# A change to a kernel

A Trainium2 kernel in raw Bass. Each change is traced through the code before it is run; then its result is given, and at the end why.

## The inputs

The reference program's inputs, by name, type and shape:

~~~text
r_dense_features: float32 [512, 128]
ids: int32 [512, 26]
tbl_0: float32 [1000, 128]
tbl_1: float32 [12500, 128]
tbl_2: float32 [1250, 128]
tbl_3: float32 [1000, 128]
tbl_4: float32 [1000, 128]
tbl_5: float32 [1000, 128]
tbl_6: float32 [125000, 128]
tbl_7: float32 [1000, 128]
tbl_8: float32 [1250, 128]
tbl_9: float32 [12500, 128]
tbl_10: float32 [1250, 128]
tbl_11: float32 [1000, 128]
tbl_12: float32 [12500, 128]
tbl_13: float32 [12500, 128]
tbl_14: float32 [12500, 128]
tbl_15: float32 [1000, 128]
tbl_16: float32 [12500, 128]
tbl_17: float32 [1000, 128]
tbl_18: float32 [1000, 128]
tbl_19: float32 [1000, 128]
tbl_20: float32 [12500, 128]
tbl_21: float32 [1000, 128]
tbl_22: float32 [1250, 128]
tbl_23: float32 [1250, 128]
tbl_24: float32 [1250, 128]
tbl_25: float32 [1250, 128]
W_top1: float32 [607, 512]
b_top1: float32 [512]
W_top2: float32 [512, 256]
b_top2: float32 [256]
W_top3: float32 [256, 1]
~~~

## The kernel

This version passes the check below.

~~~python
from contextlib import ExitStack
import concourse.bass as bass
from concourse import mybir
BATCH = 512
FEATURES = 26
DIM = 128
TILE = 128
TILES = BATCH // TILE
HIDDEN1 = 512
HIDDEN2 = 256
SLOT_PITCH = 32
ONEHOT_TABLES = [0, 3, 4, 5, 7, 11, 15, 17, 18, 19, 21]
ONEHOT_ROWS = 1000
ROW_CHUNKS = 8
ROW_PARTS = ONEHOT_ROWS // ROW_CHUNKS
ROW_PIECES = [(0, 112), (112, ROW_PARTS)]
TABLE_BUFFERS = 3
IDS_AHEAD = 3
SLOTS = FEATURES + 1
GATHERED_TABLES = [f for f in range(FEATURES) if f not in ONEHOT_TABLES]
N_ONEHOT = len(ONEHOT_TABLES)
N_GATHERED = len(GATHERED_TABLES)
DENSE_SLOT = N_ONEHOT
FIRST_GATHERED_SLOT = N_ONEHOT + 1
SLOT_FEATURE = ONEHOT_TABLES + [FEATURES] + GATHERED_TABLES
COLUMNS = SLOTS - 1
PAIR_CHUNKS = -(-COLUMNS // 4)
def dlrm_tower(nc, gather_ids, onehot_ids, spread, tables, dense_t, w_pairs, w_dense, small, w2, identity,
               out):
    F32, I32 = mybir.dt.float32, mybir.dt.int32
    F16, F32R = mybir.dt.float16, mybir.dt.float32r
    ALU, ACT = mybir.AluOpType, mybir.ActivationFunctionType
    BATCH_T = 4
    BATCHES = -(-N_GATHERED // BATCH_T)
    BATCH_SIZE = [min(BATCH_T, N_GATHERED - BATCH_T * b) for b in range(BATCHES)]
    GROUP = 4
    GROUPS = TILE // GROUP
    WARMING = 48
    CHUNKS1 = HIDDEN1 // 128
    CHUNKS2 = HIDDEN2 // 128
    BANK_BLOCKS = CHUNKS1 - 1
    ctx = ExitStack()
    with ctx:
        def sb(name, shape, dt=F32):
            return ctx.enter_context(nc.sbuf_tensor(name, shape, dt))
        def pb(name, shape):
            return ctx.enter_context(nc.psum_tensor(name, shape, F32))
        def sem(name):
            return ctx.enter_context(nc.semaphore(name))
        gather_idx = sb("gather_idx", [128, TILES, N_GATHERED], I32)
        rows = sb("rows", [128, 2, N_GATHERED, DIM])
        embT = sb("embT", [128, BATCH, SLOT_PITCH])
        pairs = sb("pairs", [128, 2, PAIR_CHUNKS, TILE])
        ident = sb("ident", [128, 128])
        ids_i = sb("ids_i", [N_ONEHOT + 1, BATCH], I32)
        ids_r = sb("ids_r", [N_ONEHOT + 1, BATCH], F32R)
        spread_f = sb("spread_f", [N_ONEHOT + 1, N_ONEHOT, ROW_PARTS])
        spread_r = sb("spread_r", [N_ONEHOT + 1, N_ONEHOT, ROW_PARTS], F32R)
        ids_h = sb("ids_h", [ROW_PARTS, N_ONEHOT, BATCH], F16)
        warmed = sb("warmed", [128, 128], F16)
        zeros = sb("zeros", [128, 128], F16)
        table = sb("table", [ROW_PARTS, TABLE_BUFFERS, ROW_CHUNKS, DIM])
        high = sb("high", [ROW_PARTS, 2, ROW_CHUNKS, DIM], F32R)
        low = sb("low", [ROW_PARTS, 2, ROW_CHUNKS, DIM], F32R)
        onehot = sb("onehot", [ROW_PARTS, 2, ROW_CHUNKS, BATCH], F32R)
        denseT = sb("denseT", [128, BATCH])
        wp = sb("wp", [128, PAIR_CHUNKS, HIDDEN1])
        wd = sb("wd", [128, 2, HIDDEN1])
        w2s = sb("w2s", [128, CHUNKS1, HIDDEN2])
        smalls = sb("smalls", [128, CHUNKS1 + 2 * CHUNKS2])
        b1s, b2s = smalls[:, 0:CHUNKS1], smalls[:, CHUNKS1:CHUNKS1 + CHUNKS2]
        w3s = smalls[:, CHUNKS1 + CHUNKS2:CHUNKS1 + 2 * CHUNKS2]
        h1 = sb("h1", [128, 2, CHUNKS1, TILE])
        h2 = sb("h2", [128, 2, CHUNKS2, TILE])
        y = sb("y", [1, BATCH])
        turned = [pb(f"turned{i}", [128, BATCH_T, TILE]) for i in range(2)]
        dots = pb("dots", [128, GROUPS, SLOT_PITCH])
        mlp = [[pb(f"mlp{s}_{i}", [128, 512]) for i in range(2)] for s in range(2)]
        half = BATCH // SLOT_PITCH
        relative = [mlp[1][i] for i in range(2)]
        selected = [dots[:, half * i:half * (i + 1), :].rearrange("p a b -> p (a b)") for i in range(2)]
        gather_ids_loaded = sem("gather_ids_loaded")
        ident_loaded = sem("ident_loaded")
        spread_loaded = sem("spread_loaded")
        onehot_ids_loaded = sem("onehot_ids_loaded")
        first_loaded = [sem(f"first_loaded{i}") for i in range(2)]
        table_loaded = [sem(f"table_loaded{i}") for i in range(TABLE_BUFFERS)]
        mlp_loaded = sem("mlp_loaded")
        dense_loaded = sem("dense_loaded")
        gathered = [[sem(f"gathered{i}_{b}") for b in range(BATCHES)] for i in range(2)]
        zeros_ready = sem("zeros_ready")
        ids_rounded = sem("ids_rounded")
        spread_rounded = sem("spread_rounded")
        ids_spread = sem("ids_spread")
        ids_relative = sem("ids_relative")
        high_ready = sem("high_ready")
        low_ready = sem("low_ready")
        onehot_ready = sem("onehot_ready")
        table_selected = sem("table_selected")
        table_placed = sem("table_placed")
        dense_placed = sem("dense_placed")
        weights_added = sem("weights_added")
        transposed = sem("transposed")
        batch_placed = [sem("batch_placed_act"), sem("batch_placed_dve")]
        pairs_zeroed = sem("pairs_zeroed")
        dots_done = sem("dots_done")
        dots_copied = [sem("dots_copied_act"), sem("dots_copied_dve")]
        layer1_done = sem("layer1_done")
        h1_ready = [sem("h1_ready_act"), sem("h1_ready_dve")]
        layer2_done = sem("layer2_done")
        h2_ready = [sem("h2_ready_act"), sem("h2_ready_dve")]
        layer3_done = sem("layer3_done")
        y_ready = sem("y_ready")
        stored = sem("stored")
        def parts(i):
            return [(0, ROW_CHUNKS // 2), (ROW_CHUNKS // 2, ROW_CHUNKS)] if i == 0 else [(0, ROW_CHUNKS)]
        def parts_before(i, chunk=0):
            return sum(len(parts(n)) for n in range(i)) + sum(first <= chunk for first, _ in parts(i))
        def parts_of(i):
            return sum(len(parts(n)) for n in range(i))
        def loads_of(i):
            return i // TABLE_BUFFERS + (i % TABLE_BUFFERS > 0)
        NAMES = {"T": "table", "D": "dots", "B": "batch", "P": "dense", "L": "layer1", "M": "layer2", "Y": "layer3"}
        STEPS = [(NAMES[w[0]], *map(int, w[1:].split("."))) for w in """
            T0 T1 B0.0 T2 B0.1 T3 T4 B0.2 T5 B0.3 T6 B1.0 T7 B1.1 T8 T9 B1.2 T10
            D0 P0 B1.3 L0 D1 B2.0 M0 P1 B2.1 Y0 L1 B2.2 M1 B2.3 Y1
            D2 P2 B3.0 B3.1 L2 B3.2 M2 B3.3 Y2
            D3 P3 L3 M3 Y3""".split()]
        def batch_no(t, b):
            return t * BATCHES + b
        def batch_placer(n):
            return 0 if n < 2 * BATCHES else n % 2
        def placed_by(engine, n):
            return sum(batch_placer(b) == engine for b in range(n))
        MLP_LOADS = [(smalls[:, :], small), (wd[:, :, :], w_dense), (w2s[:, :, :], w2)]
        MLP_LOADS += [(wp[:, c:last, :], w_pairs[:, c:last, :]) for c, last in ((0, 4), (4, PAIR_CHUNKS))]
        MLP_LOADED = 16 * len(MLP_LOADS)
        block = ctx.enter_context(nc.Block())
        @block.sync
        def _(sp):
            def load_rows(i, first, last, done):
                rows_of_part = tables[ONEHOT_TABLES[i]][:, :].rearrange("(p c) d -> p c d", c=ROW_CHUNKS)
                for a, b in ROW_PIECES:
                    sp.dma_start(table[a:b, i % TABLE_BUFFERS, first:last, :], rows_of_part[a:b, first:last, :]
                                 ).then_inc(done, 16)
            def load_table(i):
                if i >= TABLE_BUFFERS:
                    sp.wait_ge(low_ready, parts_of(i - TABLE_BUFFERS + 1))
                load_rows(i, 0, ROW_CHUNKS, table_loaded[i % TABLE_BUFFERS])
            def load_weights(n):
                dst, src = MLP_LOADS[n]
                sp.dma_start(dst, src).then_inc(mlp_loaded, 16)
            sp.dma_start(gather_idx[:, :, :], gather_ids).then_inc(gather_ids_loaded, 16)
            for n, (first, last) in enumerate(parts(0)):
                load_rows(0, first, last, first_loaded[n])
            load_table(1)
            load_table(2)
            sp.dma_start(ident[:, :], identity).then_inc(ident_loaded, 16)
            load_table(3)
            load_table(4)
            sp.dma_start(denseT[:, :], dense_t).then_inc(dense_loaded, 16)
            load_table(5)
            for n in range(len(MLP_LOADS)):
                load_table(6 + n)
                load_weights(n)
            sp.wait_ge(y_ready, TILES)
            sp.dma_start(out, y[0:1, :]).then_inc(stored, 16)
            sp.wait_ge(stored, 16)
        @block.gpsimd
        def _(pool):
            pool.wait_ge(gather_ids_loaded, 16)
            for t in range(TILES):
                for n in range(N_GATHERED):
                    b = n // BATCH_T
                    if t >= 2 and n % BATCH_T == 0:
                        pool.wait_ge(transposed, batch_no(t - 2, b) + 1)
                    pool.indirect_dma_start(
                        out=rows[:, t % 2, n, :], out_offset=None, in_=tables[GATHERED_TABLES[n]][:, :],
                        in_offset=bass.IndirectOffsetOnAxis(ap=gather_idx[:, t, n:n + 1], axis=0),
                    ).then_inc(gathered[t % 2][b], 16)
        def hidden(t, m):
            return mlp[t % 2][m // BANK_BLOCKS][:, (m % BANK_BLOCKS) * TILE:(m % BANK_BLOCKS + 1) * TILE]
        def place_batch(eng, copy, engine, t, b):
            eng.wait_ge(transposed, batch_no(t, b) + 1)
            n, s = BATCH_SIZE[b], FIRST_GATHERED_SLOT + BATCH_T * b
            bank = turned[batch_no(t, b) % 2]
            copy(embT[:, t * TILE:(t + 1) * TILE, s:s + n].rearrange("p b s -> p s b"),
                 bank[:, 0:n, :]).then_inc(batch_placed[engine], 1)
        def copy_dots(eng, copy, engine, t):
            eng.wait_ge(dots_done, t + 1)
            if t == 0:
                eng.wait_ge(pairs_zeroed, 1)
            if t >= 2:
                eng.wait_ge(layer1_done, 2 * (t - 1))
            for j in (2 * engine, 2 * engine + 1):
                block_of_j = dots[32 * j:32 * j + COLUMNS, :, 0:COLUMNS]
                for r in range(4):
                    chunks = -(-(COLUMNS - r) // 4)
                    last = copy(pairs[32 * r:32 * r + COLUMNS, t % 2, 0:chunks, GROUPS * j:GROUPS * (j + 1)],
                                block_of_j[:, :, r::4].rearrange("p g c -> p c g"))
            last.then_inc(dots_copied[engine], 1)
        @block.scalar
        def _(act):
            def copy(dst, src):
                return nc.scalar.copy(dst, src)
            def relate_ids(i):
                act.wait_ge(ids_spread, i + 1)
                nc.scalar.copy(ids_h[:, i, :], relative[i % 2][0:ROW_PARTS, :]).then_inc(ids_relative, 1)
            def split_high(i):
                for n, (first, last) in enumerate(parts(i)):
                    if i == 0:
                        act.wait_ge(first_loaded[n], 16 * len(ROW_PIECES))
                    else:
                        act.wait_ge(table_loaded[i % TABLE_BUFFERS], 16 * len(ROW_PIECES) * loads_of(i))
                    if i >= 2:
                        act.wait_ge(table_selected, i - 1)
                    nc.scalar.copy(high[:, i % 2, first:last, :], table[:, i % TABLE_BUFFERS, first:last, :]
                                   ).then_inc(high_ready, 1)
            def step(kind, t, i=0):
                if kind == "table":
                    if t + 2 < N_ONEHOT:
                        split_high(t + 2)
                    if t + IDS_AHEAD < N_ONEHOT:
                        relate_ids(t + IDS_AHEAD)
                    act.wait_ge(table_selected, t + 1)
                    nc.scalar.copy(embT[:, :, t], selected[t % 2]).then_inc(table_placed, 1)
                elif kind == "batch" and batch_placer(batch_no(t, i)) == 0:
                    place_batch(act, copy, 0, t, i)
                elif kind == "dots":
                    copy_dots(act, copy, 0, t)
                elif kind == "layer1":
                    if t == 0:
                        act.wait_ge(mlp_loaded, MLP_LOADED)
                    act.wait_ge(layer1_done, 2 * t + 1)
                    for m in range(BANK_BLOCKS):
                        last = nc.scalar.activation(h1[:, t % 2, m, :], hidden(t, m), ACT.Relu, bias=b1s[:, m:m + 1])
                    last.then_inc(h1_ready[0], 1)
                elif kind == "layer2":
                    act.wait_ge(layer2_done, CHUNKS2 * t + 1)
                    nc.scalar.activation(h2[:, t % 2, 0, :], mlp[t % 2][0][:, 0:TILE], ACT.Relu,
                                         bias=b2s[:, 0:1]).then_inc(h2_ready[0], 1)
            act.dma_start(ids_i[:, :], onehot_ids).then_inc(onehot_ids_loaded, 16)
            act.dma_start(spread_f[:, :, :], spread).then_inc(spread_loaded, 16)
            act.wait_ge(zeros_ready, 1)
            nc.scalar.activation(warmed[:, :], zeros[:, :], ACT.Identity)
            act.wait_ge(onehot_ids_loaded, 16)
            nc.scalar.copy(ids_r[:, :], ids_i[:, :]).then_inc(ids_rounded, 1)
            relate_ids(0)
            split_high(0)
            relate_ids(1)
            split_high(1)
            relate_ids(2)
            for s in STEPS:
                step(*s)
        @block.vector
        def _(dve):
            def copy(dst, src):
                return nc.vector.tensor_copy(dst, src)
            def make_onehot(i, first, last):
                if i >= 2:
                    dve.wait_ge(table_selected, i - 1)
                dve.wait_ge(ids_relative, i + 1)
                for c in range(first, last):
                    nc.vector.tensor_scalar(onehot[:, i % 2, c, :], ids_h[:, i, :], float(c),
                                            None, ALU.is_equal).then_inc(onehot_ready, 1)
            def split_low(i, first, last):
                dve.wait_ge(high_ready, parts_before(i, first))
                if i >= 2:
                    dve.wait_ge(table_selected, i - 1)
                nc.vector.tensor_tensor(low[:, i % 2, first:last, :], table[:, i % TABLE_BUFFERS, first:last, :],
                                        high[:, i % 2, first:last, :].bitcast(F32), ALU.subtract
                                        ).then_inc(low_ready, 1)
            def step(kind, t, i=0):
                if kind == "table":
                    if t + 1 < N_ONEHOT:
                        make_onehot(t + 1, 0, 2)
                        split_low(t + 1, 0, ROW_CHUNKS)
                        make_onehot(t + 1, 2, ROW_CHUNKS)
                    if t == 2:
                        dve.wait_ge(dense_loaded, 16)
                        nc.vector.tensor_copy(embT[:, :, DENSE_SLOT], denseT[:, :]).then_inc(dense_placed, 1)
                    if t + 1 == N_ONEHOT:
                        dve.wait_ge(mlp_loaded, MLP_LOADED)
                        nc.vector.tensor_tensor(wd[:, 0, :], wd[:, 0, :], wd[:, 1, :], ALU.add
                                                ).then_inc(weights_added, 1)
                elif kind == "batch" and batch_placer(batch_no(t, i)) == 1:
                    place_batch(dve, copy, 1, t, i)
                elif kind == "dots":
                    copy_dots(dve, copy, 1, t)
                elif kind == "layer1":
                    dve.wait_ge(layer1_done, 2 * (t + 1))
                    for m in range(BANK_BLOCKS, CHUNKS1):
                        last = nc.vector.tensor_scalar(h1[:, t % 2, m, :], hidden(t, m), b1s[:, m:m + 1], 0.0,
                                                       ALU.add, ALU.max)
                    last.then_inc(h1_ready[1], 1)
                elif kind == "layer2":
                    dve.wait_ge(layer2_done, CHUNKS2 * (t + 1))
                    nc.vector.tensor_scalar(h2[:, t % 2, 1, :], mlp[t % 2][1][:, 0:TILE], b2s[:, 1:2], 0.0,
                                            ALU.add, ALU.max).then_inc(h2_ready[1], 1)
                elif kind == "layer3":
                    dve.wait_ge(layer3_done, t + 1)
                    nc.vector.tensor_copy(y[0:1, t * TILE:(t + 1) * TILE], mlp[t % 2][0][0:1, 3 * TILE:4 * TILE]
                                          ).then_inc(y_ready, 1)
            nc.vector.memset(zeros[:, :], 0.0).then_inc(zeros_ready, 1)
            nc.vector.memset(pairs[:, :, :, :], 0.0).then_inc(pairs_zeroed, 1)
            dve.wait_ge(spread_loaded, 16)
            nc.vector.tensor_copy(spread_r[:, :, :], spread_f[:, :, :]).then_inc(spread_rounded, 1)
            for first, last in parts(0):
                make_onehot(0, first, last)
                split_low(0, first, last)
            for s in STEPS:
                step(*s)
        @block.tensor
        def _(pe):
            def cols(m):
                return slice(128 * m, 128 * (m + 1))
            def spread_ids(i):
                if i == 0:
                    pe.wait_ge(ids_rounded, 1)
                    pe.wait_ge(spread_rounded, 1)
                if i >= 2:
                    pe.wait_ge(ids_relative, i - 1)
                nc.tensor.matmul(relative[i % 2][0:ROW_PARTS, :], spread_r[:, i, :], ids_r[:, :], start=True, stop=True
                                 ).then_inc(ids_spread, 1)
            def step(kind, t, i=0):
                if kind == "table":
                    if t + IDS_AHEAD < N_ONEHOT:
                        spread_ids(t + IDS_AHEAD)
                    if t >= 2:
                        pe.wait_ge(table_placed, t - 1)
                    for c in range(ROW_CHUNKS):
                        pe.wait_ge(onehot_ready, t * ROW_CHUNKS + c + 1)
                        for part, ready in ((high, high_ready), (low, low_ready)):
                            if c in [first for first, _ in parts(t)]:
                                pe.wait_ge(ready, parts_before(t, c))
                            last = nc.tensor.matmul(selected[t % 2], part[:, t % 2, c, :], onehot[:, t % 2, c, :],
                                                    start=(part is high and c == 0),
                                                    stop=(part is low and c == ROW_CHUNKS - 1))
                    last.then_inc(table_selected, 1)
                elif kind == "batch":
                    n = batch_no(t, i)
                    if n == 0:
                        pe.wait_ge(ident_loaded, 16)
                    pe.wait_ge(gathered[t % 2][i], 16 * BATCH_SIZE[i] * (t // 2 + 1))
                    if n >= 2:
                        placer = batch_placer(n - 2)
                        pe.wait_ge(batch_placed[placer], placed_by(placer, n - 1))
                    for m in range(BATCH_SIZE[i]):
                        last = nc.tensor.transpose(turned[n % 2][:, m, :], rows[:, t % 2, BATCH_T * i + m, :],
                                                   ident[:, :])
                    last.then_inc(transposed, 1)
                elif kind == "dots":
                    for engine in range(2):
                        pe.wait_ge(batch_placed[engine], placed_by(engine, batch_no(t + 1, 0)))
                    if t == 0:
                        pe.wait_ge(table_placed, N_ONEHOT)
                        pe.wait_ge(dense_placed, 1)
                    if t >= 1:
                        for engine in range(2):
                            pe.wait_ge(dots_copied[engine], t)
                    for g in range(GROUPS):
                        for j in range(GROUP):
                            s = t * TILE + GROUPS * j + g
                            last = nc.tensor.matmul(dots[32 * j:32 * j + COLUMNS, g, 0:COLUMNS],
                                                    embT[:, s, 0:COLUMNS], embT[:, s, 1:SLOTS],
                                                    start=True, stop=True)
                    last.then_inc(dots_done, 1)
                elif kind == "dense":
                    if t == 0:
                        pe.wait_ge(mlp_loaded, MLP_LOADED)
                        pe.wait_ge(weights_added, 1)
                    if t >= 2:
                        pe.wait_ge(y_ready, t - 1)
                    for m in range(CHUNKS1):
                        nc.tensor.matmul(hidden(t, m), wd[:, 0, cols(m)], denseT[:, t * TILE:(t + 1) * TILE],
                                         start=(m % BANK_BLOCKS == 0), stop=False, skip_group_check=True)
                elif kind == "layer1":
                    for engine in range(2):
                        pe.wait_ge(dots_copied[engine], t + 1)
                    for m in range(CHUNKS1):
                        for c in range(PAIR_CHUNKS):
                            last = nc.tensor.matmul(hidden(t, m), wp[:, c, cols(m)], pairs[:, t % 2, c, :],
                                                    start=False, stop=(c == PAIR_CHUNKS - 1), skip_group_check=True)
                        if m >= BANK_BLOCKS - 1:
                            last.then_inc(layer1_done, 1)
                elif kind == "layer2":
                    pe.wait_ge(h1_ready[0], t + 1)
                    for m in range(CHUNKS2):
                        for c in range(CHUNKS1):
                            if m == 0 and c == BANK_BLOCKS:
                                pe.wait_ge(h1_ready[1], t + 1)
                            last = nc.tensor.matmul(mlp[t % 2][m][:, 0:TILE], w2s[:, c, 128 * m:128 * (m + 1)],
                                                    h1[:, t % 2, c, :], start=(c == 0), stop=(c == CHUNKS1 - 1))
                        last.then_inc(layer2_done, 1)
                elif kind == "layer3":
                    for c in range(CHUNKS2):
                        pe.wait_ge(h2_ready[c], t + 1)
                        last = nc.tensor.matmul(mlp[t % 2][0][0:1, 3 * TILE:4 * TILE], w3s[:, c:c + 1],
                                                h2[:, t % 2, c, :], start=(c == 0), stop=(c == CHUNKS2 - 1))
                    last.then_inc(layer3_done, 1)
            pe.wait_ge(zeros_ready, 1)
            for _ in range(WARMING):
                nc.tensor.matmul(mlp[0][0][:, 0:128], zeros[:, :], zeros[:, :], start=True, stop=True)
            for i in range(IDS_AHEAD):
                spread_ids(i)
            for s in STEPS:
                step(*s)
def pair_row(a, b):
    a, b = min(a, b), max(a, b)
    if b == FEATURES:
        return DIM + a
    return DIM + FEATURES + a * (2 * FEATURES - a - 1) // 2 + b - a - 1
def kernel(**inputs):
    import numpy as np
    import concourse.bacc as bacc
    from concourse.bass_utils import run_bass_kernel_spmd
    ids = np.asarray(inputs["ids"])
    w1 = np.asarray(inputs["W_top1"])
    place = np.full((128, PAIR_CHUNKS), w1.shape[0])
    for k in range(COLUMNS):
        for f in range(k + 1):
            row = pair_row(SLOT_FEATURE[f], SLOT_FEATURE[k + 1])
            place[32 * (k % 4) + f, k // 4] = row
    padded = np.concatenate([w1, np.zeros((1, HIDDEN1), w1.dtype)])
    spread = np.zeros((N_ONEHOT + 1, N_ONEHOT, ROW_PARTS), np.float32)
    for i in range(N_ONEHOT):
        spread[i, i, :] = 1.0
    spread[N_ONEHOT] = np.arange(0, -ONEHOT_ROWS, -ROW_CHUNKS)
    arrays = {
        "gather_ids": ids[:, GATHERED_TABLES].reshape(TILES, TILE, N_GATHERED).transpose(1, 0, 2),
        "onehot_ids": np.concatenate([ids[:, ONEHOT_TABLES].T, np.ones((1, BATCH), ids.dtype)]),
        "spread": spread,
        "dense_t": np.asarray(inputs["r_dense_features"]).T,
        "w_pairs": padded[place],
        "w_dense": np.stack([w1[0:DIM], w1[w1.shape[0] - DIM:]], axis=1),
        "small": np.concatenate([np.asarray(inputs[n]).reshape(-1, 128).T for n in ("b_top1", "b_top2", "W_top3")],
                                axis=1),
        "w2": np.asarray(inputs["W_top2"]).reshape(-1, 128, HIDDEN2).transpose(1, 0, 2),
        "identity": np.eye(128, dtype=np.float32),
    }
    arrays |= {f"tbl_{f}": np.asarray(inputs[f"tbl_{f}"]) for f in range(FEATURES)}
    arrays = {n: np.ascontiguousarray(a) for n, a in arrays.items()}
    nc = bacc.Bacc("TRN2", target_bir_lowering=False, num_devices=1)
    aps = {n: nc.dram_tensor(n, a.shape, mybir.dt.from_np(a.dtype), kind="ExternalInput").ap()
           for n, a in arrays.items()}
    out = nc.dram_tensor("out", (1, BATCH), mybir.dt.float32, kind="ExternalOutput").ap()
    dlrm_tower(nc, aps["gather_ids"], aps["onehot_ids"], aps["spread"],
               [aps[f"tbl_{f}"] for f in range(FEATURES)], aps["dense_t"], aps["w_pairs"], aps["w_dense"],
               aps["small"], aps["w2"], aps["identity"], out)
    r = run_bass_kernel_spmd(nc, [arrays], core_ids=[0])
    return r.results[0]["out"].reshape(BATCH, 1)
~~~

## The check

Each version is built for the chip and then run in the instruction-level simulator with its race detector on. The run must end, and the outputs must be finite and agree with the reference within bounds. A version can fail by a data race, a semaphore race, a deadlock, NaN or inf, wrong values, a read of memory that it has not written, or a refusal by the build. The simulator fills memory that was never written with NaN and refuses most reads of bytes that still belong to an earlier tile. The race detector takes semaphore waits and drains, with what follows from them, as order. Queue order serves between TensorE's matmuls and transposes, except in the row-tile case below; on another engine it does not order a compute instruction's write after an earlier compute instruction's read, whatever the distance. It also counts as data races, when nothing orders them, two engines on one PSUM bank and 32-partition quadrant, reads included; two matmuls from different row tiles of one tiling mode into one bank and quadrant; and two Pool instructions in which different Q7 cores both read or both write the same 16 partitions, the cores being counted from each operand's start partition. A wait on an engine's compute instruction covers its earlier compute instructions. Most reads of SBUF or PSUM bytes last written under another tensor's name are refused, padding included.

## Change 1, to the kernel above

~~~diff
--- before.py
+++ after.py
@@ -15,7 +15,8 @@
 ROW_PARTS = ONEHOT_ROWS // ROW_CHUNKS
 ROW_PIECES = [(0, 112), (112, ROW_PARTS)]
 TABLE_BUFFERS = 3
-IDS_AHEAD = 3
+ID_ROWS = 32
+IDS_AHEAD = 2
 SLOTS = FEATURES + 1
 GATHERED_TABLES = [f for f in range(FEATURES) if f not in ONEHOT_TABLES]
 N_ONEHOT = len(ONEHOT_TABLES)
@@ -52,10 +53,9 @@
         embT = sb("embT", [128, BATCH, SLOT_PITCH])
         pairs = sb("pairs", [128, 2, PAIR_CHUNKS, TILE])
         ident = sb("ident", [128, 128])
-        ids_i = sb("ids_i", [N_ONEHOT + 1, BATCH], I32)
-        ids_r = sb("ids_r", [N_ONEHOT + 1, BATCH], F32R)
-        spread_f = sb("spread_f", [N_ONEHOT + 1, N_ONEHOT, ROW_PARTS])
-        spread_r = sb("spread_r", [N_ONEHOT + 1, N_ONEHOT, ROW_PARTS], F32R)
+        ids_i = sb("ids_i", [ID_ROWS, BATCH], I32)
+        ids_f = sb("ids_f", [128, BATCH], F16)
+        spread_f = sb("spread_f", [128, N_ONEHOT, ROW_PARTS], F16)
         ids_h = sb("ids_h", [ROW_PARTS, N_ONEHOT, BATCH], F16)
         warmed = sb("warmed", [128, 128], F16)
         zeros = sb("zeros", [128, 128], F16)
@@ -89,8 +89,8 @@
         dense_loaded = sem("dense_loaded")
         gathered = [[sem(f"gathered{i}_{b}") for b in range(BATCHES)] for i in range(2)]
         zeros_ready = sem("zeros_ready")
-        ids_rounded = sem("ids_rounded")
-        spread_rounded = sem("spread_rounded")
+        ids_padded = sem("ids_padded")
+        ids_converted = sem("ids_converted")
         ids_spread = sem("ids_spread")
         ids_relative = sem("ids_relative")
         high_ready = sem("high_ready")
@@ -120,12 +120,13 @@
             return sum(len(parts(n)) for n in range(i))
         def loads_of(i):
             return i // TABLE_BUFFERS + (i % TABLE_BUFFERS > 0)
-        NAMES = {"T": "table", "D": "dots", "B": "batch", "P": "dense", "L": "layer1", "M": "layer2", "Y": "layer3"}
+        NAMES = {"T": "table", "D": "dots", "B": "batch", "P": "dense", "L": "layer1", "M": "layer2", "Y": "layer3",
+                 "X": "mixed"}
         STEPS = [(NAMES[w[0]], *map(int, w[1:].split("."))) for w in """
-            T0 T1 B0.0 T2 B0.1 T3 T4 B0.2 T5 B0.3 T6 B1.0 T7 B1.1 T8 T9 B1.2 T10
-            D0 P0 B1.3 L0 D1 B2.0 M0 P1 B2.1 Y0 L1 B2.2 M1 B2.3 Y1
-            D2 P2 B3.0 B3.1 L2 B3.2 M2 B3.3 Y2
-            D3 P3 L3 M3 Y3""".split()]
+            T0 T1 B0.0 T2 B0.1 T3 T4 B0.2 T5 B0.3 T6 B1.0 T7 B1.1 T8 B1.2 T9 B1.3 T10
+            D0 P0 B2.0 P1 B2.1 X0 B2.2 M0 B2.3 Y0
+            X1 P2 B3.0 B3.1 M1 B3.2 Y1 B3.3
+            X2 P3 M2 L3 Y2 M3 Y3""".split()]
         def batch_no(t, b):
             return t * BATCHES + b
         def batch_placer(n):
@@ -168,6 +169,7 @@
             sp.wait_ge(stored, 16)
         @block.gpsimd
         def _(pool):
+            nc.gpsimd.memset(pairs[:, :, :, :], 0.0).then_inc(pairs_zeroed, 1)
             pool.wait_ge(gather_ids_loaded, 16)
             for t in range(TILES):
                 for n in range(N_GATHERED):
@@ -186,19 +188,20 @@
             bank = turned[batch_no(t, b) % 2]
             copy(embT[:, t * TILE:(t + 1) * TILE, s:s + n].rearrange("p b s -> p s b"),
                  bank[:, 0:n, :]).then_inc(batch_placed[engine], 1)
-        def copy_dots(eng, copy, engine, t):
+        def copy_dots(eng, copy, engine, t, parts_of_tile):
             eng.wait_ge(dots_done, t + 1)
             if t == 0:
                 eng.wait_ge(pairs_zeroed, 1)
             if t >= 2:
                 eng.wait_ge(layer1_done, 2 * (t - 1))
-            for j in (2 * engine, 2 * engine + 1):
+            for j in parts_of_tile:
                 block_of_j = dots[32 * j:32 * j + COLUMNS, :, 0:COLUMNS]
                 for r in range(4):
                     chunks = -(-(COLUMNS - r) // 4)
                     last = copy(pairs[32 * r:32 * r + COLUMNS, t % 2, 0:chunks, GROUPS * j:GROUPS * (j + 1)],
                                 block_of_j[:, :, r::4].rearrange("p g c -> p c g"))
-            last.then_inc(dots_copied[engine], 1)
+            if parts_of_tile[-1] == 2 * engine + 1:
+                last.then_inc(dots_copied[engine], 1)
         @block.scalar
         def _(act):
             def copy(dst, src):
@@ -218,38 +221,37 @@
                                    ).then_inc(high_ready, 1)
             def step(kind, t, i=0):
                 if kind == "table":
+                    if t + IDS_AHEAD < N_ONEHOT:
+                        relate_ids(t + IDS_AHEAD)
                     if t + 2 < N_ONEHOT:
                         split_high(t + 2)
-                    if t + IDS_AHEAD < N_ONEHOT:
-                        relate_ids(t + IDS_AHEAD)
                     act.wait_ge(table_selected, t + 1)
                     nc.scalar.copy(embT[:, :, t], selected[t % 2]).then_inc(table_placed, 1)
                 elif kind == "batch" and batch_placer(batch_no(t, i)) == 0:
                     place_batch(act, copy, 0, t, i)
                 elif kind == "dots":
-                    copy_dots(act, copy, 0, t)
-                elif kind == "layer1":
-                    if t == 0:
-                        act.wait_ge(mlp_loaded, MLP_LOADED)
+                    copy_dots(act, copy, 0, t, (0, 1))
+                elif kind in ("mixed", "layer1"):
                     act.wait_ge(layer1_done, 2 * t + 1)
                     for m in range(BANK_BLOCKS):
                         last = nc.scalar.activation(h1[:, t % 2, m, :], hidden(t, m), ACT.Relu, bias=b1s[:, m:m + 1])
                     last.then_inc(h1_ready[0], 1)
+                    if kind == "mixed":
+                        copy_dots(act, copy, 0, t + 1, (0, 1))
                 elif kind == "layer2":
                     act.wait_ge(layer2_done, CHUNKS2 * t + 1)
                     nc.scalar.activation(h2[:, t % 2, 0, :], mlp[t % 2][0][:, 0:TILE], ACT.Relu,
                                          bias=b2s[:, 0:1]).then_inc(h2_ready[0], 1)
             act.dma_start(ids_i[:, :], onehot_ids).then_inc(onehot_ids_loaded, 16)
-            act.dma_start(spread_f[:, :, :], spread).then_inc(spread_loaded, 16)
+            act.dma_start(spread_f[0:ID_ROWS, :, :], spread).then_inc(spread_loaded, 16)
             act.wait_ge(zeros_ready, 1)
             nc.scalar.activation(warmed[:, :], zeros[:, :], ACT.Identity)
             act.wait_ge(onehot_ids_loaded, 16)
-            nc.scalar.copy(ids_r[:, :], ids_i[:, :]).then_inc(ids_rounded, 1)
+            nc.scalar.copy(ids_f[0:ID_ROWS, :], ids_i[:, :]).then_inc(ids_converted, 1)
             relate_ids(0)
             split_high(0)
             relate_ids(1)
             split_high(1)
-            relate_ids(2)
             for s in STEPS:
                 step(*s)
         @block.vector
@@ -286,13 +288,17 @@
                 elif kind == "batch" and batch_placer(batch_no(t, i)) == 1:
                     place_batch(dve, copy, 1, t, i)
                 elif kind == "dots":
-                    copy_dots(dve, copy, 1, t)
-                elif kind == "layer1":
+                    copy_dots(dve, copy, 1, t, (2, 3))
+                elif kind in ("mixed", "layer1"):
+                    if kind == "mixed":
+                        copy_dots(dve, copy, 1, t + 1, (2,))
                     dve.wait_ge(layer1_done, 2 * (t + 1))
                     for m in range(BANK_BLOCKS, CHUNKS1):
                         last = nc.vector.tensor_scalar(h1[:, t % 2, m, :], hidden(t, m), b1s[:, m:m + 1], 0.0,
                                                        ALU.add, ALU.max)
                     last.then_inc(h1_ready[1], 1)
+                    if kind == "mixed":
+                        copy_dots(dve, copy, 1, t + 1, (3,))
                 elif kind == "layer2":
                     dve.wait_ge(layer2_done, CHUNKS2 * (t + 1))
                     nc.vector.tensor_scalar(h2[:, t % 2, 1, :], mlp[t % 2][1][:, 0:TILE], b2s[:, 1:2], 0.0,
@@ -302,9 +308,9 @@
                     nc.vector.tensor_copy(y[0:1, t * TILE:(t + 1) * TILE], mlp[t % 2][0][0:1, 3 * TILE:4 * TILE]
                                           ).then_inc(y_ready, 1)
             nc.vector.memset(zeros[:, :], 0.0).then_inc(zeros_ready, 1)
-            nc.vector.memset(pairs[:, :, :, :], 0.0).then_inc(pairs_zeroed, 1)
-            dve.wait_ge(spread_loaded, 16)
-            nc.vector.tensor_copy(spread_r[:, :, :], spread_f[:, :, :]).then_inc(spread_rounded, 1)
+            for first, last in ((ID_ROWS, 64), (64, 128)):
+                nc.vector.memset(ids_f[first:last, :], 0.0).then_inc(ids_padded, 1)
+                nc.vector.memset(spread_f[first:last, :, :], 0.0).then_inc(ids_padded, 1)
             for first, last in parts(0):
                 make_onehot(0, first, last)
                 split_low(0, first, last)
@@ -316,23 +322,52 @@
                 return slice(128 * m, 128 * (m + 1))
             def spread_ids(i):
                 if i == 0:
-                    pe.wait_ge(ids_rounded, 1)
-                    pe.wait_ge(spread_rounded, 1)
+                    pe.wait_ge(ids_padded, 4)
+                    pe.wait_ge(spread_loaded, 16)
+                    pe.wait_ge(ids_converted, 1)
                 if i >= 2:
                     pe.wait_ge(ids_relative, i - 1)
-                nc.tensor.matmul(relative[i % 2][0:ROW_PARTS, :], spread_r[:, i, :], ids_r[:, :], start=True, stop=True
+                nc.tensor.matmul(relative[i % 2][0:ROW_PARTS, :], spread_f[:, i, :], ids_f[:, :], start=True, stop=True
                                  ).then_inc(ids_spread, 1)
+            def wait_dots(t):
+                for engine in range(2):
+                    pe.wait_ge(batch_placed[engine], placed_by(engine, batch_no(t + 1, 0)))
+                if t == 0:
+                    pe.wait_ge(table_placed, N_ONEHOT)
+                    pe.wait_ge(dense_placed, 1)
+                if t >= 1:
+                    for engine in range(2):
+                        pe.wait_ge(dots_copied[engine], t)
+            def dots_of(t, first, after):
+                for g in range(first, after):
+                    for j in range(GROUP):
+                        s = t * TILE + GROUPS * j + g
+                        last = nc.tensor.matmul(dots[32 * j:32 * j + COLUMNS, g, 0:COLUMNS],
+                                                embT[:, s, 0:COLUMNS], embT[:, s, 1:SLOTS],
+                                                start=True, stop=True)
+                if after == GROUPS:
+                    last.then_inc(dots_done, 1)
+            def layer1_block(t, m, first, after):
+                for c in range(first, after):
+                    last = nc.tensor.matmul(hidden(t, m), wp[:, c, cols(m)], pairs[:, t % 2, c, :],
+                                            start=False, stop=(c == PAIR_CHUNKS - 1), skip_group_check=True)
+                if after == PAIR_CHUNKS and m >= BANK_BLOCKS - 1:
+                    last.then_inc(layer1_done, 1)
             def step(kind, t, i=0):
                 if kind == "table":
                     if t + IDS_AHEAD < N_ONEHOT:
                         spread_ids(t + IDS_AHEAD)
                     if t >= 2:
                         pe.wait_ge(table_placed, t - 1)
-                    for c in range(ROW_CHUNKS):
-                        pe.wait_ge(onehot_ready, t * ROW_CHUNKS + c + 1)
-                        for part, ready in ((high, high_ready), (low, low_ready)):
-                            if c in [first for first, _ in parts(t)]:
-                                pe.wait_ge(ready, parts_before(t, c))
+                    for first, after in parts(t):
+                        order = [(part, c) for c in range(first, after) for part in (high, low)]
+                        if t == 0:
+                            order = [(part, c) for part in (high, low) for c in range(first, after)]
+                        for part, c in order:
+                            if c == first:
+                                pe.wait_ge(high_ready if part is high else low_ready, parts_before(t, c))
+                            if part is high:
+                                pe.wait_ge(onehot_ready, t * ROW_CHUNKS + c + 1)
                             last = nc.tensor.matmul(selected[t % 2], part[:, t % 2, c, :], onehot[:, t % 2, c, :],
                                                     start=(part is high and c == 0),
                                                     stop=(part is low and c == ROW_CHUNKS - 1))
@@ -350,21 +385,8 @@
                                                    ident[:, :])
                     last.then_inc(transposed, 1)
                 elif kind == "dots":
-                    for engine in range(2):
-                        pe.wait_ge(batch_placed[engine], placed_by(engine, batch_no(t + 1, 0)))
-                    if t == 0:
-                        pe.wait_ge(table_placed, N_ONEHOT)
-                        pe.wait_ge(dense_placed, 1)
-                    if t >= 1:
-                        for engine in range(2):
-                            pe.wait_ge(dots_copied[engine], t)
-                    for g in range(GROUPS):
-                        for j in range(GROUP):
-                            s = t * TILE + GROUPS * j + g
-                            last = nc.tensor.matmul(dots[32 * j:32 * j + COLUMNS, g, 0:COLUMNS],
-                                                    embT[:, s, 0:COLUMNS], embT[:, s, 1:SLOTS],
-                                                    start=True, stop=True)
-                    last.then_inc(dots_done, 1)
+                    wait_dots(t)
+                    dots_of(t, 0, GROUPS)
                 elif kind == "dense":
                     if t == 0:
                         pe.wait_ge(mlp_loaded, MLP_LOADED)
@@ -378,11 +400,16 @@
                     for engine in range(2):
                         pe.wait_ge(dots_copied[engine], t + 1)
                     for m in range(CHUNKS1):
-                        for c in range(PAIR_CHUNKS):
-                            last = nc.tensor.matmul(hidden(t, m), wp[:, c, cols(m)], pairs[:, t % 2, c, :],
-                                                    start=False, stop=(c == PAIR_CHUNKS - 1), skip_group_check=True)
-                        if m >= BANK_BLOCKS - 1:
-                            last.then_inc(layer1_done, 1)
+                        layer1_block(t, m, 0, PAIR_CHUNKS)
+                elif kind == "mixed":
+                    for engine in range(2):
+                        pe.wait_ge(dots_copied[engine], t + 1)
+                    wait_dots(t + 1)
+                    for m in range(CHUNKS1):
+                        layer1_block(t, m, 0, PAIR_CHUNKS // 2)
+                        if m < CHUNKS1 - 1:
+                            dots_of(t + 1, GROUPS * m // (CHUNKS1 - 1), GROUPS * (m + 1) // (CHUNKS1 - 1))
+                        layer1_block(t, m, PAIR_CHUNKS // 2, PAIR_CHUNKS)
                 elif kind == "layer2":
                     pe.wait_ge(h1_ready[0], t + 1)
                     for m in range(CHUNKS2):
@@ -422,13 +449,16 @@
             row = pair_row(SLOT_FEATURE[f], SLOT_FEATURE[k + 1])
             place[32 * (k % 4) + f, k // 4] = row
     padded = np.concatenate([w1, np.zeros((1, HIDDEN1), w1.dtype)])
-    spread = np.zeros((N_ONEHOT + 1, N_ONEHOT, ROW_PARTS), np.float32)
+    spread = np.zeros((ID_ROWS, N_ONEHOT, ROW_PARTS), np.float16)
     for i in range(N_ONEHOT):
         spread[i, i, :] = 1.0
     spread[N_ONEHOT] = np.arange(0, -ONEHOT_ROWS, -ROW_CHUNKS)
+    onehot_ids = np.zeros((ID_ROWS, BATCH), ids.dtype)
+    onehot_ids[0:N_ONEHOT] = ids[:, ONEHOT_TABLES].T
+    onehot_ids[N_ONEHOT] = 1
     arrays = {
         "gather_ids": ids[:, GATHERED_TABLES].reshape(TILES, TILE, N_GATHERED).transpose(1, 0, 2),
-        "onehot_ids": np.concatenate([ids[:, ONEHOT_TABLES].T, np.ones((1, BATCH), ids.dtype)]),
+        "onehot_ids": onehot_ids,
         "spread": spread,
         "dense_t": np.asarray(inputs["r_dense_features"]).T,
         "w_pairs": padded[place],
~~~

### Trace

1. The diff, hunk by hunk.
- Constants: `ID_ROWS = 32`; `IDS_AHEAD` goes 3 to 2.
- Buffers: `ids_i` [32,512]; `ids_f` [128,512] F16 and `spread_f` [128,11,125] F16 replace the F32R pair.
- Semaphores: `ids_padded` and `ids_converted` replace the rounded pair.
- STEPS: kind `X` "mixed"; batches and P1..P3 move.
- Pool: takes the `pairs` memset.
- `copy_dots`: takes quadrant lists, with a conditional increment.
- ACT: relate before split; the `mlp_loaded` wait is gone; mixed step added; `relate_ids(2)` prologue gone.
- DVE: mixed step; pad memsets.
- PE: fp16 `spread_ids`, helper functions, reordered T0, mixed step.
- Host: `spread` in float16, `onehot_ids` padded to 32 rows.

2. Pad rows: does the K=128 matmul of `spread_ids` read unwritten bytes? `ids_f` rows 0-31 come from the ACT copy of all 32 rows of `ids_i`. Rows 32-63 and 64-127 come from the two DVE memsets. `spread_f` rows 0-31 come from the DMA, the rest from memsets. The memsets increment `ids_padded` four times, and PE waits for 4, `spread_loaded` 16 and `ids_converted` 1. Every byte is written under its own name and ordered. The partition ranges start at 32 (32 long) and 64 (64 long), and the DMA moves float16 to float16, so no cast is asked of an ACT queue.

3. Is fp16 exact here? Row ids are below 1000, under 2048. The spread values are multiples of 8 down to -992. Products with 1 are exact, rows 12-31 are zero on both sides, and accumulation in PSUM is fp32. The result id-8p fits fp16 in `ids_h` as before. The matmul has both operands F16, M=125, N=512: one bank. Values hold.

4. `IDS_AHEAD = 2`: are all tables spread, and is there a cycle? The prologue spreads 0 and 1; T0..T8 spread 2..10. ACT relates 0, 1, then 2..10 at the same steps. At T0, PE spread 2 waits `ids_relative` 1, which the ACT prologue gives after `ids_spread` 1. ACT T0 waits `ids_spread` 3, then `split_high(2)` waits `table_selected` 1, which needs onehot 0, high 0 and low 0, all issued in prologues. Middle, T5: PE spread 7 waits `ids_relative` 6, i.e. relates 0..5, the last issued in ACT's T3; `table_placed` 4 comes from ACT T3. DVE `make_onehot(6)` at T5 waits `ids_relative` 7, issued at ACT T4, which only needs PE's T4 spread. T8: PE spread 10 waits 9, relate 8, issued at ACT T6. No cycle. Buffer i%2 is overwritten only after relate i-2, which is exactly `ids_relative` ≥ i-1.

5. T0 order on PE: parts (0,4) and (4,8). It issues high 0..3 with `high_ready` ≥ 1 and `onehot_ready` ≥ 1..4, low 0..3 with `low_ready` ≥ 1, then high 4..7 with `high_ready` 2 and onehot 5..8, low 4..7 with `low_ready` 2. DVE emits onehot 0-3, low, onehot 4-7, low: compatible. Start is on the first matmul, stop on the last. For t ≥ 1 the single part gives the old order, with `parts_before(t,0)` = 2+t. Sound.

6. `pairs` zeroing on Pool: who waits? `copy_dots` with t=0 runs as D0 on both ACT and DVE with `eng.wait_ge(pairs_zeroed, 1)`; later calls on those queues, including buffer 1, follow that wait. PE reaches padding rows through `dots_copied`. It is Pool's only compute instruction and writes SBUF; its operand and those of the indirect DMAs all start at partition 0, so no two Pool instructions clash.

7. P1 now precedes X0 and writes `mlp[1]`, which is `relative`. Is ACT still reading it? D0 waits `table_placed` 11, after relate 10 on ACT's queue; P1 follows D0. Closed. Nothing else writes `mlp[1]` until X1 completes its accumulation: M0 and Y0 use `mlp[0]`. P2 waits `y_ready` 1 and uses `mlp[0]`; X2 continues it while M1 and Y1 use `mlp[1]`. P3 waits `y_ready` 2, and L3 follows M2 on the other banks. The has_written bits survive, because the Trainium skill's PSUM page limits a `first_mm` clear to the bank written; dots and `turned` are other banks.

8. The mixed step on PE, X0: waits `dots_copied` ≥ 1 on both, `batch_placed[0]` ≥ 8, `batch_placed[1]` ≥ 0. Then m=0: chunks 0-2, dots groups 0-9, chunks 3-6; m=1: groups 10-20; m=2: groups 21-31, `dots_done` to 2, then chunks 3-6 and `layer1_done` 1; m=3: `layer1_done` 2. All 32 groups are covered. X2 needs all of B3: B3.3 stands directly before it; X1 has B2.3 earlier. The dots matmuls have K=128, so one row tile.

9. Do readers collide? ACT at X0 waits `layer1_done` 1, reads bank 0 while PE writes m=3 in bank 1. DVE copies dots quadrant 2 after `dots_done` 2, then waits `layer1_done` 2 and reads bank 1; ACT reads dots quadrants 0 and 1. PE returns to dots only at X1, with `dots_copied` ≥ 2 on each engine. DVE's (2,) call gives no increment, since 2 is not 3; (3,) gives one; ACT's (0,1) gives one. Each engine counts exactly one per tile.

10. `pairs` buffer reuse: `copy_dots(2)` in X1 waits `layer1_done` 2, tile 0 fully consumed; `copy_dots(3)` waits 4. `h1[0]` is rewritten in X2 after `layer1_done` 5 (ACT) or 6 (DVE), and PE finished M0 before X2's matmuls. `h2` at M2 follows Y0 likewise.

11. The removed ACT wait on `mlp_loaded`: the bias is read after `layer1_done` ≥ 1, and PE incremented that after P0's own `mlp_loaded` wait. DVE waited for it at T10. Order follows through the chain.

12. Deadlock over the tail: X2 P3 M2 L3 Y2 M3 Y3. PE P3 needs `y_ready` 2 from DVE Y1, earlier than X2 on DVE. PE M2 needs `h1_ready` 3 from X2. L3 needs `dots_copied` 4, both copies at the end of X2. DVE's L3 waits `layer1_done` 8, PE's L3 needing nothing later. Y2 needs `h2_ready` 3 from M2. The batch steps between use `turned` with n-2 placements queued earlier on ACT or DVE: at B2.3, n=11 waits n=9, placed by DVE before X0. No cycle.

13. Space falls: about 13 KB per partition of old staging becomes under 4 KB. The riskiest access is the interleaved dots write of the next tile beside layer 1; `pe.wait_ge(dots_copied[engine], t)` in `wait_dots`, called with t+1, closes it. Nothing found fails, so the forecast is a pass.

Verdict before the run: it passes the check (chance of passing: 91 in 100).

### Result

The version passed the check. It also gave the right result on a Trainium2 chip.

## Why change 1 passed

A near version failed with a data race:

~~~text
PsumBankConflict: PSUM bank conflict (core 0): Activation READ(mlp0_0) and the earlier PE WRITE(mlp0_0) both use PSUM bank 4, partitions 0-31, and nothing orders them: the earlier instruction is PE instruction #459 and engine Activation is only synchronized with PE instructions through #456.
Prior Instruction I-1340 :  PE Matmult out=[dt.float32@mlp0_0_set+128:[[512, 128], [1, 128]]] in=[dt.float32@pairs_set+256:[[1792, 128], [1, 128]], dt.float32@wp_set+1152:[[3584, 128], [1, 128]]] start_tensor_calc=False stop_tensor_calc=False tile_size=(128, 128) tile_position=(0, 0) 
[cut]
~~~

From that version to this one (the hunks that bear on the fault; 4 others are left out):

~~~diff
--- before.py
+++ after.py
@@ -235,13 +233,13 @@
                     copy_dots(act, copy, 0, t, (0, 1))
                 elif kind in ("mixed", "layer1"):
-                    for m in range(0, CHUNKS1, 2):
-                        act.wait_ge(layer1_done, CHUNKS1 * t + m + 1)
-                        nc.scalar.activation(h1[:, t % 2, m, :], hidden(t, m), ACT.Relu, bias=b1s[:, m:m + 1]
-                                             ).then_inc(h1_ready[0], 1)
+                    act.wait_ge(layer1_done, 2 * t + 1)
+                    for m in range(BANK_BLOCKS):
+                        last = nc.scalar.activation(h1[:, t % 2, m, :], hidden(t, m), ACT.Relu, bias=b1s[:, m:m + 1])
+                    last.then_inc(h1_ready[0], 1)
                     if kind == "mixed":
                         copy_dots(act, copy, 0, t + 1, (0, 1))
                 elif kind == "layer2":
                     act.wait_ge(layer2_done, CHUNKS2 * t + 1)
-                    nc.scalar.activation(h2[:, t % 2, 0, :], layer2_out(t, 0), ACT.Relu,
+                    nc.scalar.activation(h2[:, t % 2, 0, :], mlp[t % 2][0][:, 0:TILE], ACT.Relu,
                                          bias=b2s[:, 0:1]).then_inc(h2_ready[0], 1)
             act.dma_start(ids_i[:, :], onehot_ids).then_inc(onehot_ids_loaded, 16)
@@ -293,13 +291,16 @@
                     copy_dots(dve, copy, 1, t, (2, 3))
                 elif kind in ("mixed", "layer1"):
-                    for m in range(1, CHUNKS1, 2):
-                        dve.wait_ge(layer1_done, CHUNKS1 * t + m + 1)
-                        nc.vector.tensor_scalar(h1[:, t % 2, m, :], hidden(t, m), b1s[:, m:m + 1], 0.0,
-                                                ALU.add, ALU.max).then_inc(h1_ready[1], 1)
-                        if kind == "mixed":
-                            copy_dots(dve, copy, 1, t + 1, (2,) if m == 1 else (3,))
+                    if kind == "mixed":
+                        copy_dots(dve, copy, 1, t + 1, (2,))
+                    dve.wait_ge(layer1_done, 2 * (t + 1))
+                    for m in range(BANK_BLOCKS, CHUNKS1):
+                        last = nc.vector.tensor_scalar(h1[:, t % 2, m, :], hidden(t, m), b1s[:, m:m + 1], 0.0,
+                                                       ALU.add, ALU.max)
+                    last.then_inc(h1_ready[1], 1)
+                    if kind == "mixed":
+                        copy_dots(dve, copy, 1, t + 1, (3,))
                 elif kind == "layer2":
                     dve.wait_ge(layer2_done, CHUNKS2 * (t + 1))
-                    nc.vector.tensor_scalar(h2[:, t % 2, 1, :], layer2_out(t, 1), b2s[:, 1:2], 0.0,
+                    nc.vector.tensor_scalar(h2[:, t % 2, 1, :], mlp[t % 2][1][:, 0:TILE], b2s[:, 1:2], 0.0,
                                             ALU.add, ALU.max).then_inc(h2_ready[1], 1)
                 elif kind == "layer3":
@@ -351,5 +352,5 @@
                     last = nc.tensor.matmul(hidden(t, m), wp[:, c, cols(m)], pairs[:, t % 2, c, :],
                                             start=False, stop=(c == PAIR_CHUNKS - 1), skip_group_check=True)
-                if after == PAIR_CHUNKS:
+                if after == PAIR_CHUNKS and m >= BANK_BLOCKS - 1:
                     last.then_inc(layer1_done, 1)
             def step(kind, t, i=0):
~~~

The place most likely to break is one PSUM bank shared by three hidden blocks. `hidden(t, m)` puts m=0, 1 and 2 in `mlp[t % 2][0]` and only m=3 in `mlp[t % 2][1]`. ACT must not read block 0 while PE still writes block 1 or 2.

The new helper keeps `if after == PAIR_CHUNKS and m >= BANK_BLOCKS - 1:`. The first increment therefore comes with the last matmul of m=2. ACT waits `2 * t + 1`, when bank 0 is complete, and PE then writes only m=3 in the other bank. DVE waits `2 * (t + 1)`.

The near version incremented for every m, and ACT waited `CHUNKS1 * t + m + 1`. For t=0, m=0 that is 1. The message's PE write is at `mlp0_0_set+128`, with `pairs_set+256` and `wp_set+1152`: m=1, chunk 2. ACT was synchronized only through #456, and #459 is three later, which fits #456 as the end of m=0. Different columns do not help: by the PSUM skill page and the message, the hazard is bank × 32-partition quadrant. That t is 0 rather than 2 is likely, not printed.

The trace in hindsight. The forecast was right. Steps 8 and 9 decided it: step 8 places `layer1_done` 1 after m=2, step 9 has ACT read bank 0 "while PE writes m=3 in bank 1". The increment condition itself is not quoted. Step 13 names the dots write as riskiest; the near run broke instead at the layer1 bank. The result settles the checker's doubts about the F16 pad rows, the moved P1 to P3 and the shortened `IDS_AHEAD`; the chip run gave the right result.

To carry over. When a shared completion increment moves into a helper or splits into pieces, check that its count is reached only after the last write into the PSUM bank the reader touches, not just into the reader's own columns.
